# A change to a kernel

A Trainium2 kernel in raw Bass for eight cores. Each change is traced through the code before it is run; then its result is given, and at the end why.

## The inputs

From the reference program:

~~~python
kernel_name = 'mk_perceiver_d1_seqx_r4_2c4d3d'
~~~

The reference program's inputs, by name, type and shape, before any split over the cores:

~~~text
x: float32 [32, 64, 256]
ctx_1024: float32 [32, 1601, 256]
fside_1x16xSxS2_0: float32 [1, 16, 64, 1601]
L0_xattn_wq: float32 [256, 16, 16]
L0_xattn_bq: float32 [16, 16]
L0_xattn_wk: float32 [256, 16, 16]
L0_xattn_bk: float32 [16, 16]
L0_xattn_wv: float32 [256, 16, 16]
L0_xattn_bv: float32 [16, 16]
L0_xattn_wo: float32 [16, 16, 256]
L0_xattn_bo: float32 [256]
L0_attn_Wq: float32 [256, 2048]
L0_attn_Wk: float32 [256, 256]
L0_attn_Wv: float32 [256, 256]
L0_attn_Wg: float32 [256, 96]
L0_attn_Wo: float32 [2048, 256]
L0_ffn_W_router: float32 [256, 8]
L0_ffn_b_router: float32 [8]
L0_ffn_W1: float32 [8, 256, 1024]
L0_ffn_b1: float32 [8, 1024]
L0_ffn_W2: float32 [8, 1024, 256]
L0_ffn_b2: float32 [8, 256]
~~~

## The kernel

This version passes the check below. Parts that the changes do not touch are left out, as marked.

~~~python
from contextlib import ExitStack
import numpy as np
import concourse.bass as bass
from concourse import mybir
F32 = mybir.dt.float32
F32R = mybir.dt.float32r
ALU = mybir.AluOpType
ACT = mybir.ActivationFunctionType
AX = mybir.AxisListType
P = 128
NCORES = 8
B_ALL, LQ, D = 32, 64, 256
B = B_ALL // NCORES
S = 1601
TOK = B * LQ
NT = TOK // P
KC = D // P
# ... lines 18 to 20 left out
H, HD = 16, 16
NPAIR = H // 2
PR = 2 * HD
NR, QR, QS_PARTS = 4, 32, 4
GROUPS = 2 * LQ // QR
ROUNDS = KC * GROUPS
NCHUNK, NROUND = B * KC, B * ROUNDS
SP = S + 1
COLS = [(0, 384), (384, 384), (768, 418), (1186, 416)]
HALVES = [(0, 768), (768, S)]
NCOL = len(COLS)
ST = -(-S // P)
LAST = S - (ST - 1) * P
TB = -(-ST // 2)
KEYS_KEPT, SLOTS, TOTALS = 3, 6, 2 * ROUNDS
SUM_TILES = (range(0, 7), range(7, ST))
PARTS = [(k, slice(*of)) for of in ((0, HALVES[1][0]), (HALVES[1][0], SP)) for k in range(KC)]
FIRST_EVENTS = {0: [("k", 1, 0), ("k", 1, 1), ("v", 0)], 1: [("v", 1), ("v", 2), ("k", 1, 2)], 2: [("k", 1, 3), ("v", 3), ("v", 4)],
                3: [("v", 5), ("v", 6)]}
EVENTS = {4: [("k", 0, 0), ("k", 0, 1), ("v", 0)], 5: [("v", 1)], 6: [("k", 0, 2), ("k", 0, 3)], 7: [("v", 2), ("k", 1, 0), ("k", 1, 1)],
          8: [("k", 1, 2), ("k", 1, 3)], 9: [("v", 3)], 10: [("v", 4)], 11: [("v", 5), ("v", 6)]}
# ... lines 42 to 47 stand in the diff
QC = NH * DH // P
CH = GH // 2
UNITS = NT * KV
RING = 4
HEADS_OUT_AT, NORM_SUMS_AT, NORM_AT = (3, 1), (4, 0), (5, 0)
TURN_NORMED_AT, KEEP_NORMED_AT = (5, 1), (5, 1)
FILL_AT = {(6, 0): [0], (6, 1): [1], (7, 0): [2, 3], (7, 1): [4, 5], (ROUNDS, 1): [6]}
KEEP_AT = {(6, 1): [0], (7, 0): [1, 2], (7, 1): [3, 4], (ROUNDS, 1): [5], (ROUNDS, 2): [6]}
GATES_AT, MASK_AT = (ROUNDS, 1), (6, 1)
FIRST_SCORES_AT, FIRST_TOPS_AT = {(7, 1): 0, (ROUNDS, 0): 1, (ROUNDS, 3): 2}, {(ROUNDS, 0): 0, (ROUNDS, 1): 1, (ROUNDS, 3): 2}
FIRST_EXPS_AT = {(ROUNDS, 0): [(0, 0), (0, 1)], (ROUNDS, 1): [(1, 0), (1, 1)], (ROUNDS, 3): [(2, 0), (2, 1)]}
FIRST_SCALE_AT = {(ROUNDS, 3): [0, 1]}
FIRST_TURN_AT, FIRST_TURNED_AT = {(ROUNDS, 3): [0, 1]}, {(ROUNDS, 3): [0, 1]}
FIRST = 2
IN_HALVES = (UNITS - 2, UNITS - 1)
FILL_AFTER = {1: [0, 1], 2: [2, 3, 4], 3: [5, 6]}
PROJECTED = max(FILL_AFTER) + 1
FIRST_SUMS_AT, FIRST_NORM_AT, TURN_FIRST_AT, KEEP_FIRST_AT = KV + 2, KV + 3, KV + 4, KV + 5
SUM_STEPS = 2
LN = 3
MASKED = -1.0e30
NE, FF = 8, 1024
FC = FF // P
UPB = FC // 2
RAW_H = 4
# ... lines 73 to 75 left out
class Phase:
    def __init__(self, sync, gpsimd, tensor, scalar, vector, done=None):
        self.sync, self.gpsimd, self.tensor, self.scalar, self.vector, self.done = sync, gpsimd, tensor, scalar, vector, done or {}
class Shared:
    pass
def in_order(b):
    events = LAST_EVENTS if b == B - 1 else EVENTS
# ... lines 83 to 87 left out
def layer_norm(dve, nc, x_all, stats, mv, std, xn, chain, std_ready):
# ... lines 89 to 95 left out
    dve.wait_ge(std_ready, 1)
    for j in range(NT):
        last = nc.vector.tensor_scalar(xn[:, j, :], x_all[:, j, :], mv[:, j, 0:1], std[:, j:j + 1],
                                       ALU.subtract, ALU.mult)
    return last
def layer_norm_root(pool, nc, std, minus_half, chain, std_ready):
    pool.wait_ge(chain, 2 * NT + 1)
    nc.gpsimd.tensor_tensor(std[:, :], std[:, :], minus_half[:, :], ALU.pow).then_inc(std_ready, 1)
def cross_attention(nc, dram, sb, bank, sem, keep):
    ident, heads, x_all, bo_x = keep.ident, keep.heads, keep.x_all, keep.bo_x
    early, scored, late = keep.early, keep.scored, keep.late
    pair = lambda where, name, shape: [sb(where, name + part, shape, F32R) for part in ("_high", "_low")]
    cT_high = sb(early, "cT_high", [P, KC, SP], F32R)
    low_at = early.at
    cT = [cT_high, sb(early, "cT_low", [P, KC, SP], F32R)]
    raw_c = sb(Region(low_at, early.end), "raw_c", [P, KC, SP])
    wk, wv = pair(early, "wk", [P, KC, D]), pair(early, "wv", [P, KC, D])
    raw_wk, raw_wv = sb(early, "raw_wk", [P, KC, D]), sb(early, "raw_wv", [P, KC, D])
    keep.when_projected = Region(keep.early_again.at, early.at)
    KT = sb(early, "KT", [P, KEYS_KEPT, ST, QS_PARTS, QR])
    keep.when_keys_used, keep.always = Region(keep.when_projected.end, early.at), Region(early.at, early.end)
    bias = sb(scored, "bias", [P, ROUNDS, NR, ST * QR])
    V = [sb(late, f"V{r}", [P, ST, D]) for r in range(2)]
    probs = [sb(late, f"probs{r}", [P, NR, ST * QR]) for r in range(2)]
    PT = sb(late, "PT", [P, SLOTS // 2, 2, NR, ST * QR])
    QM = sb(late, "QM", [P, KC, B, 2, LQ])
    raw_out = [sb(late, f"raw_out{r}", [P, GROUPS, QR]) for r in range(2)]
    by_query = sb(late, "by_query", [P, NPAIR, HD])
    fold, same_query = sb(late, "fold", [P, 2, NR * HD]), sb(late, "same_query", [P, QR])
# ... lines 125 to 131 stand in the diff
    stats, mv, std = sb(late, "q_stats", [P, NT, 6]), sb(late, "q_mv", [P, NT, 2]), sb(late, "q_std", [P, NT])
# ... lines 133 to 140 stand in the diff
    late_loaded, bias_loaded = sem("late_loaded"), [sem(f"bias_loaded{n}") for n in range(ROUNDS)]
    w_step, bq_ready, pads_zeroed = sem("w_step"), sem("bq_ready"), sem("pads_zeroed")
    half_ready, chain, std_ready, normed = sem("half_ready"), sem("q_chain"), sem("q_std_ready"), sem("q_normed")
    xT_filled, xT_kept, q_filled, q_kept = sem("q_xT_filled"), sem("q_xT_kept"), sem("q_filled"), sem("q_kept")
# ... lines 145 to 151 stand in the diff
    def before_projection(b, event):
        return b * EVENTS_OF_BATCH + in_order(b).index(event)
    def projected(b, event):
        return before_projection(b, event) + 1
    def bank_of(b, event):
        return proj_bank[before_projection(b, event) % 2]
    def last_of_half(b, half):
        return max(b * EVENTS_OF_BATCH + n + 1 for n, event in enumerate(in_order(b)) if half_of(event) == half)
    def keys_of(n):
        return KT[:, (n + 1) % KEYS_KEPT, :, :, :]
    def tiles_of(f):
        return range(2 * f, min(2 * f + 2, ST))
    def slot_of(R):
        return R % SLOTS
    def turned_for(n, rows, r, t):
        first = GROUPS * n % SLOTS // 2
        pairs = PT[0:rows, first:first + 2] if first + 2 <= SLOTS // 2 else PT[0:rows, 0:SLOTS // 2:SLOTS // 2 - 1]
        return pairs[:, :, :, r, t * QR:(t + 1) * QR]
    def place_of_group(n, g):
        return g if GROUPS * n % SLOTS // 2 + 2 <= SLOTS // 2 else (g + 2) % GROUPS
    def events_at(R):
        b, s = divmod(R, ROUNDS)
        found = [(0, event) for event in FIRST_EVENTS.get(R, [])]
        for of, at in ((b + 1, s), (b, s + ROUNDS)):
            if 0 < of < B:
                found += [(of, event) for event in (LAST_EVENTS if of == B - 1 else EVENTS).get(at, [])]
        return found
    def sync(sp, meanwhile):
# ... lines 180 to 188 left out
        sp.dma_start(ident[:, :], dram["ident"]).then_inc(ident_loaded, 16)
# ... lines 190 to 193 left out
        sp.dma_start(raw_wv[:, :, :], chunked(dram["wv"])).then_inc(wv_loaded, 16)
        load_bias(1)
        load_bias(2)
        sp.dma_start(bo_x[:, :], dram["bo_x"]).then_inc(bo_loaded, 16)
        sp.dma_start(bv[:, :], dram["bv"]).then_inc(late_loaded, 16)
        sp.dma_start(fold[:, :, :], dram["fold"]).then_inc(late_loaded, 16)
        sp.dma_start(same_query[:, :], dram["same_query"]).then_inc(late_loaded, 16)
        load_bias(3)
        load_bias(4)
        load_context(1, 0)
        load_bias(5)
        load_bias(6)
        load_bias(7)
        load_context(1, 1)
        meanwhile(sp, 1)
        for b in range(2, B):
            for half in range(2):
                load_context(b, half)
            meanwhile(sp, b)
    def gpsimd(pool):
        def context_low(b, i):
            k, cols = PARTS[i]
            pool.wait_ge(c_high[i // KC], KC * b + i % KC + 1)
            nc.gpsimd.tensor_tensor(cT[1][:, k, cols], raw_c[:, k, cols], cT[0][:, k, cols].bitcast(F32),
                                    ALU.subtract).then_inc(c_ready, 1)
        def context_high(b, i):
            k, cols = PARTS[i]
            pool.wait_ge(c_loaded[i], 16 * (b + 1))
            nc.gpsimd.tensor_copy(cT[0][:, k, cols], raw_c[:, k, cols]).then_inc(c_high[i // KC], 1)
        nc.gpsimd.memset(keep.minus_half[:, :], -0.5).then_inc(half_ready, 1)
        pool.wait_ge(half_ready, 1)
        nc.gpsimd.memset(KT[:, :, ST - 1, :, :], 0.0).then_inc(pads_zeroed, 1)
        layer_norm_root(pool, nc, std, keep.minus_half, chain, std_ready)
        pool.wait_ge(normed, 1)
# ... lines 228 to 238 stand in the diff
            for i, (k, x, y) in enumerate(todo):
                last = nc.tensor.matmul(to, left(k, x), right(k, y), start=(i == 0), stop=(i == len(todo) - 1))
            return last
        def project(b, event):
            n = before_projection(b, event)
            pe.wait_ge(c_ready, 2 * KC * b + KC * (half_of(event) + 1))
            if event[0] == "v" and b == 0:
                pe.wait_ge(w_step, 4)
            if n >= 2:
                pe.wait_ge(p_kept, n - 1)
            to = bank_of(b, event)
            if event[0] == "k":
                c, (at, n) = event[1], COLS[event[2]]
                last = three(to[:, 0:n], lambda k, x: wk[x][:, k, c * P:(c + 1) * P], lambda k, y: cT[y][:, k, at:at + n])
            else:
                for t in tiles_of(event[1]):
                    n = rows_of(t)
                    last = three(to[0:n, (t % 2) * D:(t % 2 + 1) * D],
                                 lambda k, x: cT[x][:, k, t * P:t * P + n], lambda k, y: wv[y][:, k, :])
            last.then_inc(p_filled, 1)
        def score(R):
            n, g = divmod(R, GROUPS)
            b, c = divmod(n, KC)
            h2, at = g // 2, g % 2 * QR
            if R == 0:
                pe.wait_ge(q_kept, 2 * KC)
                pe.wait_ge(pads_zeroed, 1)
            else:
                pe.wait_ge(s_read, NR * R)
            if g == 0:
                pe.wait_ge(p_kept, max(projected(b, ("k", c, j)) for j in range(NCOL)))
            for r in range(NR):
                rows = slice(r * PR, (r + 1) * PR)
                for a in range(QS_PARTS):
# ... lines 273 to 289 stand in the diff
                pe.wait_ge(turned, 2 * GROUPS * (n + 1))
                if n:
                    pe.wait_ge(scaled, n)
                if c == 0 and b:
                    pe.wait_ge(ct_ready, b)
                if c == 0:
                    pe.wait_ge(p_kept, max(projected(b, ("v", f)) for f in range(TB)))
            for t in SUM_TILES[part]:
                rows = rows_of(t)
                for r in range(NR):
                    last = nc.tensor.matmul(out_bank[r * PR:(r + 1) * PR, 0:P], V[b % 2][0:rows, t, (NR * c + r) * PR:(NR * c + r + 1) * PR],
                                            turned_for(n, rows, r, t), start=(t == 0), stop=(t == ST - 1))
            if part == 1:
                last.then_inc(summed, 1)
        def fold_heads(n):
            pe.wait_ge(out_read, n + 1)
            if n == 0:
                pe.wait_ge(late_loaded, 3 * 16)
            for g in range(GROUPS):
                nc.tensor.matmul(out_bank[g * QR:(g + 1) * QR, folded_at], raw_out[n % 2][:, place_of_group(n, g), :],
                                 fold[:, g // 2, :], start=True, stop=True)
            for g in range(GROUPS):
                last = nc.tensor.matmul(out_bank[g * QR:(g + 1) * QR, sums_at], same_query[:, :],
                                        total[:, (GROUPS * n + g) % TOTALS, :], start=True, stop=True)
            last.then_inc(folded, 1)
        def turn_heads(b):
            pe.wait_ge(scaled, KC * (b + 1))
# ... lines 317 to 326 stand in the diff
                turn_heads((n - KC - 1) // KC)
            if R >= NROUND - ROUNDS:
                meanwhile(pe, R - NROUND + ROUNDS, 0)
            for event in events_at(R):
                project(*event)
            if g in (1, 2) and n:
                weigh(n - 1, g - 1)
            if R >= NROUND - ROUNDS:
                meanwhile(pe, R - NROUND + ROUNDS, 1)
        pe.wait_ge(ident_loaded, 16)
        pe.wait_ge(normed, 1)
        for k in range(KC):
            for j in range(NT):
                last = nc.tensor.transpose(out_bank[:, k * TOK + j * P:k * TOK + (j + 1) * P], xn[:, j, k * P:(k + 1) * P], ident[:, :])
        last.then_inc(xT_filled, 1)
        pe.wait_ge(wq_loaded, 16)
        pe.wait_ge(xT_kept, 1)
        for c in range(KC):
            for k in range(KC):
                last = nc.tensor.matmul(small_bank[:, c * TOK:(c + 1) * TOK], wq[:, k, c * P:(c + 1) * P], xnT[:, k, :],
# ... lines 347 to 352 left out
        for R in range(NROUND):
            step(R)
        n = NCHUNK - 1
        meanwhile(pe, ROUNDS, 0)
        weigh(n, 0)
        weigh(n, 1)
        meanwhile(pe, ROUNDS, 1)
        fold_heads(n)
        meanwhile(pe, ROUNDS, 2)
        turn_heads(B - 1)
        meanwhile(pe, ROUNDS, 3)
    def scalar(act, meanwhile):
        def context_high(b, i):
            k, cols = PARTS[i]
            act.wait_ge(c_loaded[i], 16 * (b + 1))
            nc.scalar.copy(cT[0][:, k, cols], raw_c[:, k, cols]).then_inc(c_high[i // KC], 1)
        def keep_projected(b, event):
            act.wait_ge(p_filled, projected(b, event))
            if event[0] == "k":
                c, (at, n) = event[1], COLS[event[2]]
                chunk = KC * b + c
                if chunk >= KEYS_KEPT:
                    act.wait_ge(s_filled, NR * GROUPS * (chunk - KEYS_KEPT + 1))
                else:
                    act.wait_ge(pads_zeroed, 1)
                nc.scalar.activation(keys_of(chunk).rearrange("p t a q -> p (t a q)")[:, at:at + n], bank_of(b, event)[:, 0:n], ACT.Identity,
                                     bias=bk[:, c:c + 1]).then_inc(p_kept, 1)
            else:
                f = event[1]
                n, m = rows_of(2 * f), len(tiles_of(f))
                if b >= 2:
                    act.wait_ge(summed, KC * (b - 1))
                nc.scalar.copy(V[b % 2][0:n, 2 * f:2 * f + m, :],
                               bank_of(b, event)[0:n, 0:m * D].rearrange("p (t c) -> p t c", t=m)).then_inc(p_kept, 1)
# ... lines 387 to 396 stand in the diff
            nc.scalar.activation(probs[R % 2][:, r, :], probs[R % 2][:, r, :], ACT.Exp, bias=neg_max[R % 2][:, r:r + 1],
                                 accum_out=total[:, R % TOTALS, r:r + 1]).then_inc(exp_done, 1)
        def keep_product(n):
            act.wait_ge(summed, n + 1)
            if n >= 2:
                act.wait_ge(folded, n - 1)
            nc.scalar.copy(raw_out[n % 2][:, :, :], out_bank[:, 0:P].rearrange("p (g q) -> p g q", g=GROUPS)).then_inc(out_read, 1)
        def step(R):
            n, g = divmod(R, GROUPS)
# ... lines 406 to 412 stand in the diff
                keep_projected(*event)
            if R >= NROUND - ROUNDS:
                meanwhile(act, R - NROUND + ROUNDS, 0)
            for r in range(NR // 2, NR):
                exponential(R, r)
            for event in todo[1:]:
                keep_projected(*event)
            if R % ROUNDS == HIGH_AT and R // ROUNDS + 1 < B:
                for i in range(KC, 2 * KC):
                    context_high(R // ROUNDS + 1, i)
            if R >= NROUND - ROUNDS:
                meanwhile(act, R - NROUND + ROUNDS, 1)
        act.dma_start(wq[:, :, :], dram["wq"].rearrange("(k p) n -> p k n", p=P)).then_inc(wq_loaded, 16)
        act.dma_start(qmask[:, :], dram["qmask"]).then_inc(q_loaded, 16)
        act.dma_start(bq[:, :], dram["bq"]).then_inc(q_loaded, 16)
        act.dma_start(bk[:, :], dram["bk"]).then_inc(q_loaded, 16)
        act.wait_ge(xT_filled, 1)
        nc.scalar.copy(xnT[:, :, :], out_bank[:, :].rearrange("p (k t) -> p k t", k=KC)).then_inc(xT_kept, 1)
# ... lines 431 to 437 left out
                keep_queries(c, h2)
        for event in in_order(0)[:NCOL]:
            keep_projected(0, event)
        for R in range(NROUND):
            step(R)
        meanwhile(act, ROUNDS, 0)
        keep_product(NCHUNK - 1)
        for x in range(1, 4):
            meanwhile(act, ROUNDS, x)
    def vector(dve, meanwhile):
        def logits(R, r):
            if R < ROUNDS and r == 0:
                dve.wait_ge(bias_loaded[R], 16)
            if R >= 2 and r == 0:
                dve.wait_ge(turned, 2 * (R - 1))
            dve.wait_ge(s_filled, NR * R + r + 1)
# ... lines 454 to 463 stand in the diff
            dve.wait_ge(exp_done, NR * R + parts.stop)
            if R >= SLOTS and half == 0:
                dve.wait_ge(summed, (R - SLOTS) // GROUPS + 1)
            nc.vector.transpose(PT[:, slot_of(R) // 2, slot_of(R) % 2, parts, :].rearrange("p r q -> p (r q)"),
                                probs[R % 2][:, parts, :].rearrange("p r q -> p (r q)")).then_inc(turned, 1)
        def scale_heads(n):
            b, c = divmod(n, KC)
            dve.wait_ge(folded, n + 1)
            nc.vector.reciprocal(inverse[:, :], out_bank[:, sums_at]).then_inc(inverted, 1)
            dve.wait_ge(inverted, n + 1)
            if c == 0 and b:
                dve.wait_ge(ct_turned, b)
            nc.vector.tensor_tensor(by_query[:, NR * c:NR * (c + 1), :], out_bank[:, folded_at].rearrange("p (r d) -> p r d", r=NR),
                                    inverse[:, :].rearrange("p (r x) -> p r x", x=1).to_broadcast([P, NR, HD]),
                                    ALU.mult).then_inc(scaled, 1)
        def keep_heads(b):
# ... lines 480 to 482 left out
        def step(R):
            n, g = divmod(R, GROUPS)
            for r in range(NR):
# ... lines 486 to 495 left out
            for x in range(2) if R >= NROUND - ROUNDS else []:
                meanwhile(dve, R - NROUND + ROUNDS, x)
# ... lines 498 to 503 left out
        layer_norm(dve, nc, x_all, stats, mv, std, xn, chain, std_ready).then_inc(normed, 1)
# ... lines 505 to 508 left out
        for i in range(2 * KC):
            k, cols = PARTS[i]
            dve.wait_ge(c_high[i // KC], i % KC + 1)
            nc.vector.tensor_tensor(cT[1][:, k, cols], raw_c[:, k, cols], cT[0][:, k, cols].bitcast(F32),
                                    ALU.subtract).then_inc(c_ready, 1)
        split_weights(wv, raw_wv, wv_loaded, 16, 2)
        for R in range(NROUND):
            step(R)
        turn(NROUND - 1, 0)
        meanwhile(dve, ROUNDS, 0)
        turn(NROUND - 1, 1)
        dve.wait_ge(late_loaded, 3 * 16)
        meanwhile(dve, ROUNDS, 1)
        scale_heads(NCHUNK - 1)
        meanwhile(dve, ROUNDS, 2)
        keep_heads(B - 1)
        meanwhile(dve, ROUNDS, 3)
    done = {"heads": (ct_ready, B), "projected": (p_filled, EVENTS_OF_BATCH * B), "kept": (p_kept, EVENTS_OF_BATCH * B),
            "scored": (s_read, NR * NROUND), "keys": (s_filled, NR * GROUPS * (NCHUNK - 1))}
    return Phase(sync, gpsimd, tensor, scalar, vector, done)
def gated_attention(nc, dram, sb, bank, sem, keep, cross):
    x_all, CT, ident = keep.x_all, keep.heads, keep.ident
    projected, stacked, always, scored = keep.when_projected, keep.when_keys_used, keep.always, keep.scored_again
    where = [projected, scored]
    wo_x, wk = sb(always, "wo_x", [P, KC, D]), sb(projected, "a_wk", [P, KC, KV * 2 * DH])
    wv, wg = sb(projected, "a_wv", [P, KC, KV * DH]), sb(projected, "a_wg", [P, KC, NH * 3])
    wq, wo = sb(projected, "a_wq", [P, KC, NH * DH]), sb(scored, "a_wo", [P, QC, D])
# ... lines 536 to 556 left out
    wo_x_loaded, wo_loaded, mask_ready, zeroed = sem("wo_x_loaded"), sem("wo_loaded"), sem("mask_ready"), sem("a_zeroed")
    h_filled, h_added = sem("h_filled"), sem("h_added")
    chain, std_ready, normed = sem("a_chain"), sem("a_std_ready"), sem("a_normed")
    xT_filled, xT_kept, twice_ready = sem("a_xT_filled"), sem("a_xT_kept"), sem("twice_ready")
    p_filled, kept_act, kept_dve = sem("p_filled"), sem("p_kept_act"), sem("p_kept_dve")
    gate_step, gate_ready = sem("gate_step"), sem("gate_ready")
    s_filled, top_ready, exp_done = sem("a_s_filled"), sem("a_top_ready"), sem("a_exp_done")
# ... lines 564 to 574 left out
    def meanwhile_sync(sp, b):
        chunked = lambda ap: ap.rearrange("(k p) n -> p k n", p=P)
        of_kv, rest = slice(0, GH * DH), slice(GH * DH, NH * DH)
# ... lines 578 to 580 left out
        if b == B - 1:
            sp.wait_ge(*cross["projected"])
            sp.dma_start(wk[:, :, :], chunked(dram["a_wk"])).then_inc(w_loaded, 16)
            sp.dma_start(wq[:, :, of_kv], chunked(dram["a_wq"])[:, :, of_kv]).then_inc(wq_loaded[0], 16)
            sp.dma_start(wg[:, :, :], chunked(dram["a_wg"])).then_inc(w_loaded, 16)
            sp.dma_start(wv[:, :, :], chunked(dram["a_wv"])).then_inc(w_loaded, 16)
            sp.wait_ge(*cross["keys"])
            sp.dma_start(raw_causal[:, :], dram["causal"]).then_inc(late_loaded, 16)
            sp.dma_start(wq[:, :, rest], chunked(dram["a_wq"])[:, :, rest]).then_inc(wq_loaded[1], 16)
            sp.wait_ge(*cross["scored"])
            sp.dma_start(wo[:, :, :], chunked(dram["a_wo"])).then_inc(wo_loaded, 16)
    def zero(pool, j):
        nc.gpsimd.memset(KB[j][:, :, :, :, :], 0.0).then_inc(zeroed, 1)
        nc.gpsimd.memset(VB[j][:, :, :, :, :], 0.0).then_inc(zeroed, 1)
    def twice(pool, j):
        pool.wait_ge(xT_kept, j + 1)
        for half in range(2):
            last = nc.gpsimd.tensor_copy(xn_twice[j][:, :, :, half, :], xnT[j][:, :, :].rearrange("p k (b s) -> p k b s", s=LQ))
        last.then_inc(twice_ready, 1)
    def gpsimd(pool):
        pool.wait_ge(*cross["projected"])
        norm_root(pool, 0)
        zero(pool, 0)
        twice(pool, 0)
        pool.wait_ge(*cross["scored"])
        zero(pool, 1)
        norm_root(pool, 1)
        twice(pool, 1)
    def heads_out(pe, j):
        if j == 0:
            pe.wait_ge(*cross["kept"])
        pe.wait_ge(wo_x_loaded, 16)
        to = fill_bank[0] if j == 0 else h_bank
        for k in range(KC):
            last = nc.tensor.matmul(to[:, 0:D], CT[:, k, j * P:(j + 1) * P], wo_x[:, k, :], start=(k == 0), stop=(k == KC - 1))
        last.then_inc(h_filled, 1)
    def turn_normed(pe, j):
        pe.wait_ge(normed, j + 1)
        to = fill_bank[1] if j == 0 else h_bank
        for k in range(KC):
            last = nc.tensor.transpose(to[:, D + k * P:D + (k + 1) * P], xn[j][:, k * P:(k + 1) * P], ident[:, :])
        last.then_inc(xT_filled, 1)
    def project(pe, j, n, part):
        kind, i = FILLS[n]
        to = fill_at(j, n)
        if part == 0:
# ... lines 627 to 631 left out
            if kind == "v":
                pe.wait_ge(twice_ready, j + 1)
# ... lines 634 to 652 left out
    def scores(pe, m):
        j, kv = m // KV, m % KV
        if m == 0:
            pe.wait_ge(mask_ready, 2)
            pe.wait_ge(*cross["scored"])
        if m >= 2:
            pe.wait_ge(exp_done, m - 1)
# ... lines 660 to 670 left out
    def turn(pe, m):
        if m >= 2:
            pe.wait_ge(t_kept, m - 1)
        for c in range(CH):
# ... lines 675 to 678 left out
            last = nc.tensor.transpose(turn_bank[m % 2][:, c * P:(c + 1) * P], A[m % RING][:, 2 * c:2 * c + 2, :], ident[:, :])
# ... lines 680 to 702 left out
    def meanwhile_tensor(pe, a, f):
# ... lines 704 to 707 left out
        for n in FILL_AT.get((a, f), []):
            for part in range(2):
                project(pe, 0, n, part)
        for m in FIRST_TURN_AT.get((a, f), []):
# ... lines 712 to 714 left out
    def tensor(pe, meanwhile):
        pe.wait_ge(*cross["heads"])
        heads_out(pe, 1)
        for n in range(1, UNITS + 2):
# ... lines 719 to 730 left out
            for i in FILL_AFTER.get(n, []):
                for part in range(2):
                    project(pe, 1, i, part)
            meanwhile(pe, n)
    def keep_projection(eng, j, n, copy):
# ... lines 736 to 738 left out
        if kind == "q":
            if (j, i) == (0, 0):
                eng.wait_ge(*cross["keys"])
            return copy(QT[j][:, CH * i:CH * (i + 1), :], src[:, :].rearrange("p (c t) -> p c t", c=CH), float(DH) ** -0.5)
        eng.wait_ge(zeroed, 2 * (j + 1))
        for half in range(2):
            rows = slice(half * DH, (half + 1) * DH)
            if kind == "k":
                last = copy(KB[j][rows, :, :, half, :], src[rows, :].rearrange("p (v b s) -> p v b s", v=KV, b=2), 1.0)
            else:
                last = copy(VB[j][rows, :, :, half, :], src[rows, :].rearrange("p (b v d) -> p b v d", b=2, v=KV), 1.0)
# ... lines 750 to 758 left out
    def norm_sums(dve, j):
        if j == 0:
            dve.wait_ge(keep.bo_added, 1)
# ... lines 762 to 769 left out
    def norm_root(pool, j):
        pool.wait_ge(chain, LN * (j + 1))
        nc.gpsimd.tensor_tensor(std[j][:, :], std[j][:, :], keep.minus_half[:, 0:1], ALU.pow).then_inc(std_ready, 1)
    def norm(dve, j):
        dve.wait_ge(std_ready, j + 1)
        nc.vector.tensor_scalar(xn[j][:, :], x_all[:, j, :], mv[j][:, 0:1], std[j][:, :], ALU.subtract, ALU.mult).then_inc(normed, 1)
    def keep_normed(act, j):
        act.wait_ge(xT_filled, j + 1)
        nc.scalar.copy(xnT[j][:, :, :], (fill_bank[1] if j == 0 else h_bank)[:, D:2 * D].rearrange("p (k t) -> p k t", k=KC)).then_inc(xT_kept, 1)
# ... lines 779 to 788 left out
    def tops(dve, m):
        r = m % RING
        dve.wait_ge(s_filled, m + 1)
        if m >= RING:
            dve.wait_ge(exp_done, m - RING + 1)
        nc.vector.tensor_reduce(neg_top[r][:, :], score_bank[m % 2][:, :].rearrange("p (h s) -> p h s", h=GH),
                                AX.X, ALU.max, negate=True).then_inc(top_ready, 1)
    def exponentials(act, m, part):
# ... lines 797 to 804 left out
        if part == 1:
            last.then_inc(exp_done, 1)
        elif m in IN_HALVES:
            last.then_inc(exp_half, 1)
    def scale(dve, m, part=None):
        r, j, kv = m % RING, m // KV, m % KV
        heads_from, n = ((part or 0) * CH, GH if part is None else CH)
        before = SUM_STEPS * (m + len([u for u in IN_HALVES if u < m]) + (part or 0))
# ... lines 813 to 815 left out
        else:
            dve.wait_ge(exp_done, m + 1)
# ... lines 818 to 830 left out
    def keep_turned(act, m):
# ... lines 832 to 834 left out
        nc.scalar.copy(AT[m % 2][:, :, :, :], turn_bank[m % 2][:, :].rearrange("p (c b t) -> p c b t", c=CH, b=2)).then_inc(t_kept, 1)
    def keep_out(act, m):
# ... lines 837 to 839 left out
        nc.scalar.copy(OT[m % 2][:, :, :, :].rearrange("p c b t -> p b c t"),
# ... lines 841 to 844 left out
    def meanwhile_vector(dve, a, f):
# ... lines 846 to 849 left out
        for n in KEEP_AT.get((a, f), []):
# ... lines 851 to 854 left out
        if (a, f) == MASK_AT:
            dve.wait_ge(late_loaded, 2 * 16)
            nc.vector.tensor_copy(causal[:, :], raw_causal[:, :]).then_inc(mask_ready, 1)
            nc.vector.tensor_copy(ident_r[:, :], ident[:, :]).then_inc(mask_ready, 1)
        for m in FIRST_SCALE_AT.get((a, f), []):
# ... lines 860 to 862 left out
    def vector(dve, meanwhile):
        norm_sums(dve, 1)
        norm(dve, 1)
        for n in range(1, UNITS + 2):
# ... lines 867 to 879 left out
            for i in FILL_AFTER.get(n, []):
# ... lines 881 to 884 left out
            meanwhile(dve, n)
        add_out(dve, 1)
    def meanwhile_scalar(act, a, f):
        if (a, f) == KEEP_NORMED_AT:
            keep_normed(act, 0)
        for n in KEEP_AT.get((a, f), []):
            if FILLS[n] in ON_ACT:
                keep_on_scalar(act, 0, n)
        for m in FIRST_TURNED_AT.get((a, f), []):
            keep_turned(act, m)
        for m, part in FIRST_EXPS_AT.get((a, f), []):
            exponentials(act, m, part)
    def scalar(act, meanwhile):
        for n in range(1, UNITS + 2):
            if FIRST <= n < UNITS:
                keep_turned(act, n)
            if PROJECTED <= n and n + 2 < UNITS:
                exponentials(act, n + 2, 0)
            if n <= UNITS:
                keep_out(act, n - 1)
            if n == 1:
                keep_normed(act, 1)
            if n + 2 < UNITS:
                for part in range(1 if PROJECTED <= n else 0, 2):
                    exponentials(act, n + 2, part)
            for i in FILL_AFTER.get(n, []):
                if FILLS[i] in ON_ACT:
                    keep_on_scalar(act, 1, i)
            meanwhile(act, n)
    meanwhile = Phase(meanwhile_sync, None, meanwhile_tensor, meanwhile_scalar, meanwhile_vector)
    return Phase(None, gpsimd, tensor, scalar, vector, {"added": (w_added, NT), "first_tile": (o_filled, KV)}), meanwhile
def experts(nc, dram, out, sb, bank, sem, keep, cross, gated):
    pair = lambda where, name, shape: [sb(where, name + part, shape, F32R) for part in ("_high", "_low")]
    first_at, rest, small = keep.late_again, keep.scored_last, keep.small
    raw_w1, raw_w2 = [sb(first_at, "raw_w1_0", [P, KC, FF])], [sb(first_at, "raw_w2_0", [P, FC, D])]
    w1 = [pair(first_at, f"w1_{r}", [P, KC, FF]) for r in range(2)]
    w2 = [pair(first_at, "w2_0", [P, FC, D]), pair(keep.early_last, "w2_1", [P, FC, D])]
    raw_w1.append(sb(keep.early_last, "raw_w1_1", [P, KC, FF]))
    raw_w2.append(sb(keep.early_last, "raw_w2_1", [P, FC, D]))
    b1, b2 = sb(small, "b1", [P, NE, FC]), sb(rest, "b2", [P, NE, D])
    wr, br, which = sb(small, "wr", [P, KC, NE]), sb(small, "br", [P, NE]), sb(small, "which", [P, NE])
    stats = [sb(small, f"f_stats{j}", [P, 6]) for j in range(NT)]
    mv, std = [sb(small, f"f_mv{j}", [P, 2]) for j in range(NT)], [sb(small, f"f_std{j}", [P, 1]) for j in range(NT)]
    logit, best = sb(small, "logit", [P, NT, NE]), sb(small, "best", [P, NT, NE])
    place = sb(small, "place", [P, NT, NE], mybir.dt.uint32)
    placef = sb(small, "placef", [P, NT, NE])
    first, second = sb(small, "first", [P, NT, NE]), sb(small, "second", [P, NT, NE])
    total, share = sb(small, "f_total", [P, NT]), sb(small, "share", [P, NE * NT])
    beside = small
    xn, xnT = sb(beside, "f_xn", [P, NT, D]), sb(beside, "f_xnT", [P, KC, TOK])
# ... lines 935 to 942 left out
    chain, std_ready, normed = sem("f_chain"), sem("f_std_ready"), sem("f_normed")
# ... lines 944 to 947 left out
    x_all, ident = keep.x_all, keep.ident
# ... lines 949 to 956 left out
    def sync(sp):
# ... lines 958 to 963 left out
        sp.wait_ge(*cross["heads"])
# ... lines 965 to 998 left out
    def norm_root(pool, j):
        pool.wait_ge(chain, LN * (j + 1))
        nc.gpsimd.tensor_tensor(std[j][:, :], std[j][:, :], keep.minus_half[:, 0:1], ALU.pow).then_inc(std_ready, 1)
    def norm(dve, j):
        dve.wait_ge(std_ready, j + 1)
# ... lines 1004 to 1006 left out
    def turn_normed(pe, j):
        pe.wait_ge(normed, j + 1)
        for k in range(KC):
            nc.tensor.transpose(turned(j, k), xn[:, j, k * P:(k + 1) * P], ident[:, :]).then_inc(xT_filled, 1)
    def keep_whole(act, j):
        for k in range(KC):
            act.wait_ge(xT_filled, KC * j + k + 1)
            nc.scalar.copy(of_tile(xnT, j, k), turned(j, k)).then_inc(xT_kept, 1)
    def keep_high(act, j):
        for k in range(KC):
            nc.scalar.copy(of_tile(allT[0], j, k), turned(j, k)).then_inc(xT_high, 1)
# ... lines 1018 to 1021 left out
    def meanwhile_tensor(pe, n):
        if n == TURN_FIRST_AT:
            turn_normed(pe, 0)
    def meanwhile_scalar(act, n):
        if n == KEEP_FIRST_AT:
            keep_whole(act, 0)
            keep_high(act, 0)
            weights_high(act, nc.scalar.copy, 1, 0)
    def meanwhile_vector(dve, n):
# ... lines 1031 to 1036 left out
    def gpsimd(pool):
        norm_root(pool, 0)
        norm_root(pool, 1)
# ... lines 1040 to 1110 left out
    def weights_high(eng, copy, e, n):
# ... lines 1112 to 1114 left out
        copy(ws[n][e % 2][0][:, :, :], raws[n][e % 2][:, :, :]).then_inc(w_high[n], 1)
    def scalar(act):
# ... lines 1117 to 1142 left out
        weights_high(act, nc.scalar.copy, 2, 0)
        for e in range(1, NE):
            relu(e)
            if e + 2 < NE:
                weights_high(act, nc.scalar.copy, e + 2, 0)
# ... lines 1148 to 1218 left out
    return Phase(sync, gpsimd, tensor, scalar, vector), Phase(None, None, meanwhile_tensor, meanwhile_scalar, meanwhile_vector)
def build_program(nc, dram, out):
    with ExitStack() as ctx:
        SIZE = nc.sbuf_bytes_remaining() if callable(nc.sbuf_bytes_remaining) else nc.sbuf_bytes_remaining
        SIZE = SIZE // 128 * 128 - 256
# ... lines 1224 to 1227 left out
        def sb(where, name, shape, dt=F32):
            size = -(-4 * int(np.prod(shape[1:])) // 32) * 32
            assert where.at + size <= where.end, (name, where.at + size - where.end)
            tensor = nc.alloc_sbuf_tensor_at(name, shape, dt, offset=where.at)
            where.at += size
            return tensor
# ... lines 1234 to 1237 left out
        late = region(scored.end, base + SIZE - scored.end)
        at = lambda r, skip=0: region(r.at + skip, r.end - r.at - skip)
        keep = Shared()
        keep.early, keep.scored, keep.late = early, scored, late
        keep.early_again, keep.scored_again = at(early), at(scored)
        keep.early_last, keep.scored_last, keep.late_again, keep.small = at(early), at(scored), at(late), at(late, WEIGHTS)
        keep.ident, keep.heads = sb(kept, "ident", [P, P]), sb(kept, "heads", [P, KC, TOK])
        keep.minus_half = sb(kept, "minus_half", [P, NT])
        keep.x_all, keep.bo_x = sb(kept, "x_all", [P, NT, D]), sb(kept, "bo_x", [P, D])
        V1 = late.at + 4 * ST * D
        keep.starting = region(V1, 4 * ST * D)
        bank = [ctx.enter_context(nc.psum_tensor(f"bank{n}", [P, BANK], F32)) for n in range(8)]
        sem = lambda name: ctx.enter_context(nc.semaphore(name))
        keep.bo_added = sem("bo_added")
        cross = cross_attention(nc, dram, sb, bank, sem, keep)
        gated, meanwhile = gated_attention(nc, dram, sb, bank, sem, keep, cross.done)
        ffn, between = experts(nc, dram, out, sb, bank, sem, keep, cross.done, gated.done)
        block = ctx.enter_context(nc.Block())
        @block.sync
        def _(sp):
            cross.sync(sp, meanwhile.sync)
            ffn.sync(sp)
        @block.gpsimd
        def _(pool):
            cross.gpsimd(pool)
            gated.gpsimd(pool)
            ffn.gpsimd(pool)
        @block.tensor
        def _(pe):
            cross.tensor(pe, meanwhile.tensor)
            gated.tensor(pe, between.tensor)
            ffn.tensor(pe)
        @block.scalar
        def _(act):
            cross.scalar(act, meanwhile.scalar)
            gated.scalar(act, between.scalar)
            ffn.scalar(act)
        @block.vector
        def _(dve):
            cross.vector(dve, meanwhile.vector)
            gated.vector(dve, between.vector)
            ffn.vector(dve)
SPLIT = ("x", "ctxT")
def laid_out(inputs):
# ... lines 1282 to 1287 left out
    r = {
# ... lines 1289 to 1291 left out
        .reshape(KC, NR, 2, LQ // QR, QR, ST, QS_PARTS, QR).transpose(0, 2, 3, 6, 4, 1, 5, 7).reshape(ROUNDS, P, NR, ST * QR),
# ... lines 1293 to 1297 left out
        "bv": a["L0_xattn_bv"].reshape(NPAIR, 2, HD).transpose(0, 2, 1).reshape(P, 2),
        "wo_x": a["L0_xattn_wo"].reshape(NPAIR, 2, HD, D).transpose(1, 0, 2, 3).reshape(D, D),
# ... lines 1300 to 1311 left out
        "fold": ((row[:, None, None] // HD % 2 == np.arange(2)[None, :, None])
                 & (row[:, None, None] // PR * HD + row[:, None, None] % HD == np.arange(NR * HD)[None, None, :])).astype(f),
        "same_query": (row[:, None] % QR == np.arange(QR)[None, :]).astype(f),
        "qmask": np.where(row[:, None] // HD % 2 == np.arange(2)[None, :], f(HD ** -0.5), f(0)),
        "ident": np.eye(P, dtype=f),
# ... lines 1317 to 1321 left out
def kernel(**inputs):
# ... lines 1323 to 1328 left out
    dram = {name: nc.dram_tensor("in_" + name, of_core(name, 0).shape, mybir.dt.from_np(v.dtype), kind="ExternalInput").ap()
# ... lines 1330 to 1334 left out
    return np.concatenate([r["out"].reshape(B, LQ, D) for r in result.results])
~~~

## The check

Each version is built for the chip and then run in the instruction-level simulator with its race detector on. The run must end, and the outputs must be finite and agree with the reference within bounds. A version can fail by a data race, a semaphore race, a deadlock, NaN or inf, wrong values, a read of memory that it has not written, or a refusal by the build. The simulator fills memory that was never written with NaN and refuses most reads of bytes that still belong to an earlier tile.

## Change 1, to the kernel above

~~~diff
--- before.py
+++ after.py
@@ -42,6 +42,8 @@
 LAST_EVENTS = {4: [("k", 0, 0), ("k", 0, 1), ("v", 0)], 5: [("v", 1), ("v", 2)], 6: [("k", 0, 2), ("k", 0, 3)],
                7: [("k", 1, 0), ("k", 1, 1), ("k", 1, 2)], 8: [("k", 1, 3), ("v", 3), ("v", 4)], 9: [("v", 5)], 10: [("v", 6)]}
 HIGH_AT = 4
+FIRST_SPLITS = {(3, 1): ["high0", "high1", "low0"], (4, 1): ["low1"], (5, 1): ["low2", "low3"]}
+SPLITS = {(0, 1): ["high0", "high1"], (1, 1): ["low0"], (2, 1): ["low1"], (5, 0): ["low2"], (5, 1): ["low3"]}
 EVENTS_OF_BATCH = KC * NCOL + TB
 NH, KV, DH = 32, 4, 64
 GH = NH // KV
@@ -125,7 +127,8 @@
     qmask, bk, bv, bq = sb(late, "qmask", [P, 2]), sb(late, "bk", [P, KC]), sb(late, "bv", [P, 2]), sb(late, "bq", [P, KC])
     bqm = sb(late, "bqm", [P, KC, 2])
     top = [sb(late, f"top{r}", [P, NR]) for r in range(2)]
-    neg_row = [sb(late, f"neg_row{r}", [P, QR]) for r in range(2)]
+    by_quarter = [sb(late, f"by_quarter{r}", [QR, QS_PARTS, NR]) for r in range(2)]
+    neg_row = [sb(late, f"neg_row{r}", [QR, NR]) for r in range(2)]
     neg_max = [sb(late, f"neg_max{r}", [P, NR]) for r in range(2)]
     total = sb(late, "total", [P, TOTALS, NR])
     inverse = sb(late, "inverse", [P, NR])
@@ -133,8 +136,7 @@
     wq = sb(keep.starting, "wq", [P, KC, D])
     xn, xnT = sb(keep.starting, "q_xn", [P, NT, D]), sb(keep.starting, "q_xnT", [P, KC, TOK])
     score_bank, proj_bank, out_bank, small_bank = bank[0:4], bank[4:6], bank[6], bank[7]
-    folded_at, sums_at, tops_at = slice(P, P + NR * HD), slice(P + NR * HD, P + NR * HD + NR), slice(0, P)
-    spread_at = [slice(P + NR * r, P + NR * (r + 1)) for r in range(2)]
+    folded_at, sums_at = slice(P, P + NR * HD), slice(P + NR * HD, P + NR * HD + NR)
     heads_at = slice(BANK - P, BANK)
     wk_loaded, wv_loaded, x_loaded, wq_loaded = sem("wk_loaded"), sem("wv_loaded"), sem("x_loaded"), sem("wq_loaded")
     ident_loaded, q_loaded, bo_loaded = sem("ident_loaded"), sem("q_loaded"), sem("bo_loaded")
@@ -145,7 +147,7 @@
     c_loaded, c_high, c_ready = [sem(f"c_loaded{i}") for i in range(2 * KC)], [sem(f"c_high{i}") for i in range(2)], sem("c_ready")
     p_filled, p_kept = sem("c_projected"), sem("c_projection_kept")
     s_filled, s_read = sem("s_filled"), sem("s_read")
-    tops_turned, neg_ready, neg_spread, neg_kept = sem("tops_turned"), sem("neg_ready"), sem("neg_spread"), sem("neg_kept")
+    tops_moved, neg_ready, neg_spread = sem("tops_moved"), sem("neg_ready"), sem("neg_spread")
     exp_done, turned = sem("exp_done"), sem("turned")
     summed, out_read, folded, inverted, scaled = sem("summed"), sem("out_read"), sem("folded"), sem("inverted"), sem("scaled")
     ct_turned, ct_ready = sem("ct_turned"), sem("ct_ready")
@@ -228,11 +230,42 @@
         pool.wait_ge(bo_loaded, 16)
         nc.gpsimd.tensor_tensor(x_all[:, :, :], x_all[:, :, :],
                                 bo_x[:, :].rearrange("p (a n) -> p a n", a=1).to_broadcast([P, NT, D]), ALU.add).then_inc(keep.bo_added, 1)
-        for b in range(1, B):
-            for i in range(KC):
+        def move_tops(R):
+            pool.wait_ge(s_read, NR * (R + 1))
+            if R >= 2:
+                pool.wait_ge(neg_ready, R - 1)
+            for a in range(QS_PARTS):
+                if a:
+                    pool.wait_ge(tops_moved, QS_PARTS * R + a)
+                nc.gpsimd.tensor_copy(by_quarter[R % 2][:, a, :], top[R % 2][a * QR:(a + 1) * QR, :]).then_inc(tops_moved, 1)
+        def spread_tops(R):
+            pool.wait_ge(neg_ready, R + 1)
+            pool.wait_ge(tops_moved, QS_PARTS * (R + 1))
+            if R >= 2:
+                pool.wait_ge(exp_done, NR * (R - 1))
+            for a in range(QS_PARTS):
+                if a:
+                    pool.wait_ge(neg_spread, QS_PARTS * R + a)
+                nc.gpsimd.tensor_copy(neg_max[R % 2][a * QR:(a + 1) * QR, :], neg_row[R % 2][:, :]).then_inc(neg_spread, 1)
+        def split_context(b, what):
+            i = int(what[-1])
+            if what[:-1] == "high":
                 context_high(b, i)
-            for i in range(2 * KC):
+                pool.wait_ge(c_high[i // KC], KC * b + i % KC + 1)
+            else:
                 context_low(b, i)
+                pool.wait_ge(c_ready, 2 * KC * b + i + 1)
+        pool.wait_ge(keep.bo_added, 1)
+        for R in range(NROUND):
+            b, s = divmod(R, ROUNDS)
+            splits = {} if b == B - 1 else SPLITS if b else FIRST_SPLITS
+            for what in splits.get((s, 0), []):
+                split_context(b + 1, what)
+            move_tops(R)
+            spread_tops(R)
+            pool.wait_ge(neg_spread, QS_PARTS * (R + 1))
+            for what in splits.get((s, 1), []):
+                split_context(b + 1, what)
     def tensor(pe, meanwhile):
         def three(to, left, right):
             todo = [(k, x, y) for k in range(KC) for x, y in ((0, 0), (0, 1), (1, 0))]
@@ -273,17 +306,6 @@
                     last = nc.tensor.matmul(score_bank[r][a * QR:(a + 1) * QR, 0:ST * QR], QM[rows, c, b, h2, at:at + QR],
                                             keys_of(n)[rows, :, a, :], start=True, stop=True)
                 last.then_inc(s_filled, 1)
-        def turn_tops(R):
-            pe.wait_ge(s_read, NR * (R + 1))
-            if R:
-                pe.wait_ge(neg_kept, R)
-            nc.tensor.matmul(small_bank[0:NR, tops_at], top[R % 2][:, :], ident[:, :], start=True, stop=True).then_inc(tops_turned, 1)
-        def spread_tops(R):
-            pe.wait_ge(neg_ready, R + 1)
-            for a in range(QS_PARTS):
-                last = nc.tensor.matmul(small_bank[a * QR:(a + 1) * QR, spread_at[R % 2]], neg_row[R % 2][0:NR, :],
-                                        ident[0:NR, 0:NR], start=True, stop=True)
-            last.then_inc(neg_spread, 1)
         def weigh(n, part):
             b, c = divmod(n, KC)
             if part == 0:
@@ -317,10 +339,8 @@
             nc.tensor.transpose(out_bank[:, heads_at], by_query[:, :, :], ident[:, :]).then_inc(ct_turned, 1)
         def step(R):
             n, g = divmod(R, GROUPS)
-            turn_tops(R)
             if R + 1 < NROUND:
                 score(R + 1)
-            spread_tops(R)
             if g == 3 and n:
                 fold_heads(n - 1)
             if g == 0 and n > KC and n % KC == 1:
@@ -387,10 +407,8 @@
         def keep_queries(c, h2):
             nc.scalar.activation(QM[:, c, :, h2, :], small_bank[:, c * TOK:(c + 1) * TOK].rearrange("p (b q) -> p b q", b=B), ACT.Identity,
                                  bias=bqm[:, c, h2:h2 + 1], scale=qmask[:, h2:h2 + 1]).then_inc(q_kept, 1)
-        def keep_spread(R):
-            act.wait_ge(neg_spread, R + 1)
-            nc.scalar.copy(neg_max[R % 2][:, :], small_bank[:, spread_at[R % 2]]).then_inc(neg_kept, 1)
-            act.wait_ge(neg_kept, R + 1)
+        def wait_largest(R):
+            act.wait_ge(neg_spread, QS_PARTS * (R + 1))
             if R >= TOTALS:
                 act.wait_ge(folded, (R - TOTALS) // GROUPS + 1)
         def exponential(R, r):
@@ -406,7 +424,7 @@
             todo = events_at(R)
             if g == 3 and n:
                 keep_product(n - 1)
-            keep_spread(R)
+            wait_largest(R)
             for r in range(NR // 2):
                 exponential(R, r)
             for event in todo[:1]:
@@ -454,10 +472,10 @@
             nc.vector.tensor_tensor_reduce(probs[R % 2][:, r, :], score_bank[r][:, 0:ST * QR], bias[:, R % ROUNDS, r, :], 1.0, LOWEST,
                                            ALU.add, ALU.max, top[R % 2][:, r:r + 1]).then_inc(s_read, 1)
         def largest(R):
-            dve.wait_ge(tops_turned, R + 1)
+            dve.wait_ge(tops_moved, QS_PARTS * (R + 1))
             if R >= 2:
-                dve.wait_ge(neg_spread, R - 1)
-            nc.vector.tensor_reduce(neg_row[R % 2][0:NR, :], small_bank[0:NR, tops_at].rearrange("p (a q) -> p q a", a=QS_PARTS),
+                dve.wait_ge(neg_spread, QS_PARTS * (R - 1))
+            nc.vector.tensor_reduce(neg_row[R % 2][:, :], by_quarter[R % 2][:, :, :].rearrange("q a r -> q r a"),
                                     AX.X, ALU.max, negate=True).then_inc(neg_ready, 1)
         def turn(R, half):
             parts = slice(half * NR // 2, (half + 1) * NR // 2)
~~~

### Trace

1. Hunks in order.
 - Constants: adds `FIRST_SPLITS` and `SPLITS`, keyed (round in batch, 0 or 1).
 - Buffers: adds `by_quarter` [32, 4, 4] twice and makes `neg_row` [32, 4] twice.
 - PSUM: drops `tops_at` and `spread_at` in `small_bank` (bank 7).
 - Semaphores: `tops_moved` replaces `tops_turned`, and `neg_kept` goes.
 - Pool: the plain loop over context splits becomes a loop over NROUND rounds with `move_tops`, `spread_tops` and interleaved `split_context`.
 - PE: loses `turn_tops` and `spread_tops`.
 - Scalar: `keep_spread` becomes `wait_largest`.
 - Vector: `largest` reads `by_quarter` instead of bank 7.

2. Sizes. B = 4, KC = 2, GROUPS = 4, ROUNDS = 8, NROUND = 32. `neg_row` was 32 floats (128 B) and is now 16 B, padded to 32. `by_quarter` is 64 B. Two of each take 192 B against 256 B before, so space shrinks.

3. Operands. `move_tops` copies `top[a*32:(a+1)*32, :]` to partitions 0..31. Its starts are 0, 32, 64, 96, and both sides lie in SBUF, so the Pool never touches PSUM. `largest` reads [32, 4, 4] as q r a and reduces over a, giving [32, 4]; `neg_row` is [32, 4]. Both shapes agree. The values agree too: the maximum over four quarters for each query, negated, then copied to four quadrants of `neg_max`.

4. Is `top` read before it is written or rewritten too soon? Trip R = 0: `pool.wait_ge(s_read, 4)` follows four `logits` writes. Copies raise `tops_moved` to 4, and `largest(0)` waits 4. At R = 2 `logits(2, r)` rewrites `top[0]`. The Vector queue has already passed `largest(0)`, which waited for all four copies. Closed.

5. The other double buffers.
 - `by_quarter[0]` at R = 2 waits `neg_ready` 1, so `largest(0)` has read it.
 - `neg_row[0]` at R = 2 waits `neg_spread` 4, so the copies of round 0 are done.
 - `neg_max[0]` at R = 2 waits `exp_done` 4, so the exps of round 0 are done.
 - At R = 31: `s_read` 128, `neg_ready` 30 then 32, `tops_moved` 128, `exp_done` 120.
 The skill on the GPSIMD engine warns that consecutive Pool instructions are no barrier between Q7 cores. Here each following copy waits for the last count, and `spread_tops` waits on `neg_ready` from the Vector engine.

6. Do the splits arrive in time for PE? Batch 1: `high0`, `high1`, `low0` come after round 3 and `low1` after round 4. PE step 4 issues `score(5)` and then projects `("k", 0, 0)`, needing `c_ready` 4 + 2 = 6 if columns below 768 are half 0. Pool round 4 needs only `s_read` 20, from `score(4)` in step 3. `low2` and `low3` follow round 5, before step 6 needs 8. For a middle batch, `low2` at (5, 0) needs `c_high[1]`, raised by Scalar at the end of its step 4; that step needs `neg_spread` only through round 4. No cycle shows here. `raw_c` overlays `cT_low`; the subtraction is in place, as before, behind `c_loaded` and `c_high`. The wait inside `load_context` is left out.

7. Removed PE work: its waits were `s_read`, `neg_kept`, `neg_ready`. `score(R + 1)` carries its own `s_read` wait, projections have `p_kept`, and weighing has `turned`. Bank 7 loses a reader and a writer, which removes conflicts. Closed as far as printed.

8. What else must the Pool do, and when? The block calls `cross.gpsimd(pool)`, then `gated.gpsimd(pool)`. The second holds `norm_root(pool, 0)`, whose `.then_inc(std_ready, 1)` is the first `std_ready` of that phase. Before the change the first phase ended with the batch 3 splits; now it ends after Pool round 31. Does anyone need `std_ready` 1 before then?

9. `NORM_AT = (5, 0)`, and the Vector step runs `meanwhile(dve, R - NROUND + ROUNDS, x)` for x in 0, 1. R = 29 gives a = 5, so `norm(dve, 0)` falls at R = 29. The call line in `meanwhile_vector` is left out. However, the printed `gated.vector` calls only `norm(dve, 1)`, and the printed `meanwhile_scalar` runs `keep_normed(act, 0)` at (5, 1). Tile 0's norm is therefore part of the interleaved work, at the place its constant names. It begins `dve.wait_ge(std_ready, j + 1)`, that is 1.

10. Follow the queues at R = 29.
 - Vector has issued `logits` for rounds up to 29, so `s_read` can reach 120, and it stops at `std_ready` 1.
 - Pool finishes round 29, enters `move_tops(30)`, and waits for `s_read` 4 * 31 = 124.
 - Those increments belong to `logits(30, r)` in Vector step 30, behind the stopped wait.
 - `norm_root(pool, 0)` stands behind Pool rounds 30 and 31.
 Vector waits for Pool and Pool waits for Vector.

11. Could some other engine or earlier increment open it? `std_ready` of the gated phase is `a_std_ready`; `layer_norm_root` raises the distinct `q_std_ready`. Only `norm_root` in `gated.gpsimd` raises the former. Might Vector compute `logits(30)` ahead, inside hidden lines of step 29? The printed drain after the loop begins with `turn(NROUND - 1, 0)`, and the loop over r stands at the head of each step, so logits are issued for the step's own round. Scalar is also caught: `keep_normed(act, 0)` at (5, 1) waits for `xT_filled`, which needs `normed` 1 from the same stopped norm.

12. Weighing. The handoffs of tops, the buffer reuse and the split timing close. The moved position of `norm_root(pool, 0)` behind 32 rounds does not: Vector at round 29 and Pool at round 30 each hold what the other needs, on every schedule. Nothing found earlier would fail first, so the forecast is a deadlock late in the last batch. The remaining doubt is the hidden call line of the norm.

Verdict before the run: it deadlocks (chance of passing: 4 in 100).

### Result

The version deadlocked.

~~~text
DeadlockException: Deadlock detected!
simulate(): machine quiescent with 42 timeline(s) still parked — deadlock:
  core 0 I-241: parked on SemWait { wait: SyncWait { sync_type: semaphore, id: 138, ant_name: Some("s_read"), wait_mode: sem_ge_imm, wait_value: Some(128), wait_reg: None }, receive_overhead_ns: 0 }
  core 0 I-2610: parked on SemWait { wait: SyncWait { sync_type: semaphore, id: 163, ant_name: Some("a_normed"), wait_mode: sem_ge_imm, wait_value: Some(1), wait_reg: None }, receive_overhead_ns: 29 }
  core 0 I-4240: parked on SemWait { wait: SyncWait { sync_type: semaphore, id: 164, ant_name: Some("a_xT_filled"), wait_mode: sem_ge_imm, wait_value: Some(1), wait_reg: None }, receive_overhead_ns: 8 }
[cut]
~~~

## Trying a fix

Steps 8 to 11 found this: `a_normed` 1 and `a_xT_filled` 1 follow the `norm(dve, 0)` that `norm_root(pool, 0)` must release, while `s_read` 128 needs the blocked rounds. The repair must interleave `norm_root`, `zero` and `twice` for tile 0 with Pool's rounds. The message is cut.

~~~diff
--- before.py
+++ after.py
@@ -213,5 +213,5 @@
                 load_context(b, half)
             meanwhile(sp, b)
-    def gpsimd(pool):
+    def gpsimd(pool, meanwhile):
         def context_low(b, i):
             k, cols = PARTS[i]
@@ -267,4 +267,6 @@
             for what in splits.get((s, 1), []):
                 split_context(b + 1, what)
+            if R >= NROUND - ROUNDS:
+                meanwhile(pool, R - NROUND + ROUNDS)
     def tensor(pe, meanwhile):
         def three(to, left, right):
@@ -616,9 +618,12 @@
             last = nc.gpsimd.tensor_copy(xn_twice[j][:, :, :, half, :], xnT[j][:, :, :].rearrange("p k (b s) -> p k b s", s=LQ))
         last.then_inc(twice_ready, 1)
+    def meanwhile_gpsimd(pool, a):
+        if a == NORM_SUMS_AT[0]:
+            pool.wait_ge(*cross["projected"])
+            norm_root(pool, 0)
+            zero(pool, 0)
+        if a == KEEP_NORMED_AT[0]:
+            twice(pool, 0)
     def gpsimd(pool):
-        pool.wait_ge(*cross["projected"])
-        norm_root(pool, 0)
-        zero(pool, 0)
-        twice(pool, 0)
         pool.wait_ge(*cross["scored"])
         zero(pool, 1)
@@ -930,5 +935,5 @@
                     keep_on_scalar(act, 1, i)
             meanwhile(act, n)
-    meanwhile = Phase(meanwhile_sync, None, meanwhile_tensor, meanwhile_scalar, meanwhile_vector)
+    meanwhile = Phase(meanwhile_sync, meanwhile_gpsimd, meanwhile_tensor, meanwhile_scalar, meanwhile_vector)
     return Phase(None, gpsimd, tensor, scalar, vector, {"added": (w_added, NT), "first_tile": (o_filled, KV)}), meanwhile
 def experts(nc, dram, out, sb, bank, sem, keep, cross, gated):
@@ -1278,5 +1283,5 @@
         @block.gpsimd
         def _(pool):
-            cross.gpsimd(pool)
+            cross.gpsimd(pool, meanwhile.gpsimd)
             gated.gpsimd(pool)
             ffn.gpsimd(pool)
~~~

After Pool round 28 the root needs only Vector's sums of step 28, so `norm(dve, 0)` in step 29 is released. `twice(pool, 0)` after round 29 needs only step 29 of the other engines, and round 30 follows. Counts, operand places and the `projected` wait stay as they were. The left-out bodies of `meanwhile_vector` and of Vector's step could hide another wait, and a race behind the deadlock could now show; both seem less likely than a pass. Chance of passing: 87 in 100.

The patched version passed the check.

The run confirms the placement inside the Pool loop; it was not run on a chip. The patch cures the fault and keeps the tops on the Pool. The Pool's rounds now wait for more: `move_tops(29)` stands behind tile 0's `chain` wait and `zero(pool, 0)`, and `move_tops(30)` behind `xT_kept` 1. `zero(pool, 0)` could stand earlier if the `projected` wait is all that it needs, but the places of `KB[0]` and `VB[0]` are left out. That `zero` and `twice` must be interleaved along with the root is not shown either, because `FILLS` is left out; only the need to move `norm_root` follows from the printed lines. The forecast's claims about steps 28 and 29 rest partly on left-out Vector lines.

## Why change 1 failed

Rule, from the code: each engine runs its queue in order, so nothing in `gated.gpsimd(pool)` starts before `cross.gpsimd(pool)` ends. A count that another engine needs before one of its rounds must therefore not stand on the Pool's queue behind a wait for that round. It may be raised inside the loop at an earlier round, ahead of the loop if its own inputs are ready there, or on another engine.

Before the change the Pool loop held only context splits and waited for no tops. A chip would hang too: by the Trainium skill's page on debugging hangs, an unsatisfiable set of waits is a hang (not run).

The trace in hindsight. The forecast was right and reached the real cause. Steps 8 to 10 decided it.

Step 7 is false in "Bank 7 loses a reader and a writer": two kinds of PE matmul and two readers go, the Scalar copy and the Vector reduction. Step 6 is false in "Pool round 4 needs only `s_read` 20": `move_tops(4)` also waits for `neg_ready` 3, and `spread_tops(4)` for `neg_ready` 5 and `exp_done` 12, so the round also leans on the Vector engine's `largest` and on the Scalar engine's exponentials. Neither slip touches the cause.

Steps 4, 9, 10 and 11 rested on left-out lines: the order of `logits` and `largest` in the Vector step, and the call of `norm(dve, 0)`. The pass of the patched version supports the reading of that call. The visible part of the message does not show in which round the Pool stopped. No second fault showed.

To carry over. When an engine's queue gains per-round work that waits on another engine, list everything that still stands behind that loop on its queue, and check whether the other engine waits for any of it before its last round.
